# A change to a kernel

A Trainium2 kernel in Tile for eight cores. Each change is traced through the code before it is run; then its result is given, and at the end why.

## The inputs

From the reference program:

~~~python
kernel_name = 'mk_seq_preln_d1_jaxref_r2_0fa339'
~~~

The reference program's inputs, by name, type and shape, before any split over the cores:

~~~text
L0_attn_x: bfloat16 [2, 4096, 512]
L0_attn_ln_gamma: bfloat16 [512]
L0_attn_ln_beta: bfloat16 [512]
L0_attn_W_in: bfloat16 [2048, 512]
L0_attn_conv_w: bfloat16 [1024, 1, 4]
L0_attn_conv_b: bfloat16 [1024]
L0_attn_A_log: bfloat16 [1024, 16]
L0_attn_D_param: bfloat16 [1024]
L0_attn_W_xproj: bfloat16 [33, 1024]
L0_attn_W_dt: bfloat16 [1024, 33]
L0_attn_b_dt: bfloat16 [1024]
L0_attn_W_out: bfloat16 [512, 1024]
L0_ffn_cond: bfloat16 [4, 2048, 256]
L0_ffn_mask: bfloat16 [4, 2048]
L0_ffn_W_shared: bfloat16 [512, 512]
L0_ffn_W_expert: bfloat16 [512, 512]
L0_ffn_W_gate: bfloat16 [512, 7]
L0_ffn_bias: bfloat16 [512]
~~~

## The kernel

This version passes the check below. Parts that the changes do not touch are left out, as marked.

~~~python
from concourse import mybir
import concourse.bass as bass
DT = mybir.dt
ALU = mybir.AluOpType
ACTF = mybir.ActivationFunctionType
AX = mybir.AxisListType
BF = DT.bfloat16
FP = DT.float32
T = 512
NCH = 8
NS = 16
EPS = 1e-5
LIMIT = 9.9
def input_shard_spec():
    return {}
def clamped_layer(tc, ins, out):
    import contextlib
    nc = tc.nc
    V, S, G, PE = nc.vector, nc.scalar, nc.gpsimd, nc.tensor
    x_in = ins["L0_attn_x"]
    xpd = nc.dram_tensor("clamp_xp", [128, 33], FP)
    with contextlib.ExitStack() as es:
        cp = es.enter_context(tc.tile_pool(name="c_const", bufs=1))
        wk = es.enter_context(tc.tile_pool(name="c_wk", bufs=1))
        pm = es.enter_context(tc.psum_pool(name="c_ps", bufs=3))
        def load(shape, src, name):
            t = cp.tile(shape, BF, name=name)
            nc.sync.dma_start(out=t[:], in_=src)
            return t
        def f32(t, shape, name):
            r = cp.tile(shape, FP, name=name)
            V.tensor_copy(out=r[:], in_=t[:])
            return r
        idf = cp.tile([128, 128], FP, name="c_idf")
        G.memset(idf[:], 1.0)
        G.affine_select(out=idf[:], in_=idf[:], pattern=[[-1, 128]], compare_op=ALU.is_equal,
                        fill=0.0, base=0, channel_multiplier=1)
        ident = cp.tile([128, 128], BF, name="c_ident")
        V.tensor_copy(out=ident[:], in_=idf[:])
        mhalf = cp.tile([128, 1], FP, name="c_mhalf")
# ... lines 41 to 45 left out
        bdt = f32(load([128, 8], ins["L0_attn_b_dt"][:].rearrange("(m p) -> p m", p=128), "c_bdt"), [128, 8], "c_bdtf")
        dp = f32(load([128, 8], ins["L0_attn_D_param"][:].rearrange("(m p) -> p m", p=128), "c_dp"), [128, 8], "c_dpf")
        al = load([128, 8, NS], ins["L0_attn_A_log"][:].rearrange("(m p) n -> p m n", p=128), "c_al")
        wg = load([128, 4, 7], ins["L0_ffn_W_gate"][:].rearrange("(k p) e -> p k e", p=128), "c_wg")
        fb = load([128, 512], ins["L0_ffn_bias"][:].partition_broadcast(128), "c_fb")
        A = cp.tile([128, 8, NS], FP, name="c_A")
        S.activation(A[:], al[:], ACTF.Exp)
        V.tensor_scalar(out=A[:], in0=A[:], scalar1=-1.0, scalar2=None, op0=ALU.mult)
        iA = cp.tile([128, 8, NS], FP, name="c_iA")
        V.tensor_scalar(out=iA[:], in0=A[:], scalar1=1e-8, scalar2=None, op0=ALU.add)
        V.reciprocal(out=iA[:], in_=iA[:])
        def transposed(nm, src, rows, cols, name):
            nr, nk = (rows + 127) // 128, (cols + 127) // 128
            p = min(rows, 128)
            pk = min(cols, 128)
            nat = wk.tile([p, nr, cols], BF, name=f"{name}_n", tag="c_nat")
            nc.sync.dma_start(out=nat[:], in_=src.rearrange("(j p) k -> p j k", p=p))
            t = cp.tile([pk, nk, rows], BF, name=name)
            for k in range(nk):
                for j in range(nr):
                    tp = pm.tile([pk, p], BF, name="c_tp", tag="c_tp")
# ... lines 67 to 75 left out
        h = cp.tile([128, 8, NS], FP, name="c_h")
        xpre = cp.tile([128, 8, 131], FP, name="c_xpre")
        def rows_of(ps_shape, lhs, rhs, n, name):
            ps = pm.tile(ps_shape, FP, name=name, tag="c_mm")
            for k in range(n):
                PE.matmul(ps[:], lhsT=lhs(k), rhs=rhs(k), start=(k == 0), stop=(k == n - 1))
            return ps
        def norm(src, dst, sc, off):
            bst = wk.tile([128, 6], FP, name="c_bst")
            V.bn_stats(out=bst[:], in_=src[:])
            mv = wk.tile([128, 2], FP, name="c_mv")
            V.bn_aggr(out=mv[:], in_=bst[:])
            rs = wk.tile([128, 1], FP, name="c_rs")
            V.tensor_scalar(out=rs[:], in0=mv[:, 1:2], scalar1=sc, scalar2=off, op0=ALU.mult, op1=ALU.add)
            G.tensor_tensor(out=rs[:], in0=rs[:], in1=mhalf[:], op=ALU.pow)
            V.tensor_scalar(out=dst[:], in0=src[:], scalar1=mv[:, 0:1], scalar2=rs[:, 0:1], op0=ALU.subtract, op1=ALU.mult)
        def tile_of_tokens(bb, t0):
            xt = wk.tile([128, 512], BF, name="c_xt")
            nc.sync.dma_start(out=xt[:], in_=x_in[bb, bass.ds(t0, 128), :])
            xn = wk.tile([128, 512], BF, name="c_xn")
            norm(xt, xn, 1.0 + EPS, EPS * EPS)
            xnT = wk.tile([128, 4, 128], BF, name="c_xnT")
            for k in range(4):
                tp = pm.tile([128, 128], BF, name="c_tp", tag="c_tp")
                PE.transpose(out=tp[:], in_=xn[:, k * 128:(k + 1) * 128], identity=ident[:])
                V.tensor_scalar(out=xnT[:, k, :], in0=tp[:], scalar1=gam[:, k:k + 1], scalar2=bet[:, k:k + 1],
                                op0=ALU.mult, op1=ALU.add)
            zs = wk.tile([128, 8, 128], FP, name="c_zs")
            for m in range(16):
                ps = rows_of([128, 128], lambda k: wiT[:, k, m * 128:(m + 1) * 128], lambda k: xnT[:, k, :], 4, "c_pi")
                if m < 8:
                    V.tensor_copy(out=xpre[:, m, 3:131], in_=ps[:])
                else:
                    S.activation(zs[:, m - 8, :], ps[:], ACTF.Silu)
            acc = wk.tile([128, 8, 128], FP, name="c_acc")
            V.tensor_copy(out=acc[:], in_=cb[:].unsqueeze(2).to_broadcast([128, 8, 128]))
            for m in range(8):
                for k in range(4):
                    V.scalar_tensor_tensor(out=acc[:, m, :], in0=xpre[:, m, k:k + 128], scalar=cw[:, m, k:k + 1],
                                           in1=acc[:, m, :], op0=ALU.mult, op1=ALU.add)
            V.tensor_copy(out=xpre[:, :, 0:3], in_=xpre[:, :, 128:131])
            xs = wk.tile([128, 8, 128], BF, name="c_xs")
            S.activation(xs[:], acc[:], ACTF.Silu)
            ps = rows_of([128, 33], lambda k: xs[:, k, :], lambda k: wxT[:, k, :], 8, "c_px")
            xp = wk.tile([128, 33], FP, name="c_xp")
            V.tensor_copy(out=xp[:], in_=ps[:])
            nc.sync.dma_start(out=xpd[:], in_=xp[:])
            bc = wk.tile([128, 128, 33], FP, name="c_bc")
            nc.sync.dma_start(out=bc[:].rearrange("p t n -> p (t n)"),
                              in_=xpd[:].rearrange("t n -> (t n)").partition_broadcast(128))
            ps = rows_of([33, 128], lambda k: wxT[:, k, :], lambda k: xs[:, k, :], 8, "c_pq")
            xpb = wk.tile([33, 128], BF, name="c_xpb")
            V.tensor_copy(out=xpb[:], in_=ps[:])
            dtt = wk.tile([128, 8, 128], FP, name="c_dt")
            for m in range(8):
                ps = rows_of([128, 128], lambda k: wdT[:, 0, m * 128:(m + 1) * 128], lambda k: xpb[:], 1, "c_pd")
                S.activation(dtt[:, m, :], ps[:], ACTF.Softplus, bias=bdt[:, m:m + 1])
            V.tensor_scalar(out=dtt[:], in0=dtt[:], scalar1=0.001, scalar2=None, op0=ALU.add)
            y = wk.tile([128, 8, 128], FP, name="c_y")
            W = 16
            for t1 in range(0, 128, W):
                ts = slice(t1, t1 + W)
                a = wk.tile([128, W, 8, NS], FP, name="c_a", bufs=2)
                v = wk.tile([128, W, 8, NS], FP, name="c_v", bufs=2)
                def over(t):
                    return t.unsqueeze(2).to_broadcast([128, W, NS])
                def state(t):
                    return t.unsqueeze(1).to_broadcast([128, W, NS])
                for m in range(8):
                    V.tensor_tensor(out=a[:, :, m, :], in0=over(dtt[:, m, ts]), in1=state(A[:, m, :]), op=ALU.mult)
                S.activation(a[:], a[:], ACTF.Exp)
                V.tensor_scalar(out=v[:], in0=a[:], scalar1=-1.0, scalar2=1.0, op0=ALU.mult, op1=ALU.add)
                for m in range(8):
                    V.tensor_tensor(out=v[:, :, m, :], in0=v[:, :, m, :], in1=state(iA[:, m, :]), op=ALU.mult)
                    V.tensor_tensor(out=v[:, :, m, :], in0=v[:, :, m, :], in1=bc[:, ts, 1:1 + NS], op=ALU.mult)
                    V.tensor_tensor(out=v[:, :, m, :], in0=v[:, :, m, :], in1=over(xs[:, m, ts]), op=ALU.mult)
                for t in range(W):
                    V.tensor_tensor(out=a[:, t], in0=a[:, t], in1=h[:] if t == 0 else v[:, t - 1], op=ALU.mult)
                    V.tensor_tensor(out=v[:, t], in0=v[:, t], in1=a[:, t], op=ALU.add)
                    V.tensor_scalar(out=v[:, t], in0=v[:, t], scalar1=10.0, scalar2=-10.0, op0=ALU.min, op1=ALU.max)
                V.tensor_copy(out=h[:], in_=v[:, W - 1])
                for m in range(8):
                    V.tensor_tensor(out=a[:, :, m, :], in0=v[:, :, m, :], in1=bc[:, ts, 1 + NS:33], op=ALU.mult)
                    V.tensor_reduce(out=y[:, m, ts], in_=a[:, :, m, :], axis=AX.X, op=ALU.add)
            yz = wk.tile([128, 8, 128], BF, name="c_yz")
            for m in range(8):
                V.scalar_tensor_tensor(out=y[:, m, :], in0=xs[:, m, :], scalar=dp[:, m:m + 1], in1=y[:, m, :],
                                       op0=ALU.mult, op1=ALU.add)
            V.tensor_tensor(out=yz[:], in0=y[:], in1=zs[:], op=ALU.mult)
            ps = rows_of([128, 512], lambda k: yz[:, k, :], lambda k: woT[:, k, :], 8, "c_po")
            x2 = wk.tile([128, 512], FP, name="c_x2")
            V.tensor_tensor(out=x2[:], in0=ps[:], in1=xt[:], op=ALU.add)
            xf = wk.tile([128, 512], BF, name="c_xf")
            norm(x2, xf, 1.0, EPS)
            xfT = wk.tile([128, 4, 128], BF, name="c_xfT")
            for k in range(4):
                tp = pm.tile([128, 128], BF, name="c_tp", tag="c_tp")
                PE.transpose(out=tp[:], in_=xf[:, k * 128:(k + 1) * 128], identity=ident[:])
                V.tensor_copy(out=xfT[:, k, :], in_=tp[:])
            ps = rows_of([128, 7], lambda k: xfT[:, k, :], lambda k: wg[:, k, :], 4, "c_pg")
            lg = wk.tile([128, 8], FP, name="c_lg")
            V.memset(lg[:], -3.0e38)
            V.tensor_copy(out=lg[:, 0:7], in_=ps[:])
            m8 = wk.tile([128, 8], FP, name="c_m8")
            V.max(out=m8[:], in_=lg[:])
            nm = wk.tile([128, 1], FP, name="c_nm")
            V.tensor_scalar(out=nm[:], in0=m8[:, 0:1], scalar1=-1.0, scalar2=None, op0=ALU.mult)
            e2 = wk.tile([128, 2], FP, name="c_e2")
            S.activation(e2[:], m8[:, 0:2], ACTF.Exp, bias=nm[:])
            den = wk.tile([128, 1], FP, name="c_den")
            V.tensor_tensor(out=den[:], in0=e2[:, 0:1], in1=e2[:, 1:2], op=ALU.add)
            V.reciprocal(out=den[:], in_=den[:])
            V.tensor_scalar(out=e2[:], in0=e2[:], scalar1=den[:, 0:1], scalar2=None, op0=ALU.mult)
            ws = wk.tile([128, 1], FP, name="c_ws")
            V.tensor_tensor(out=ws[:], in0=e2[:, 0:1], in1=e2[:, 1:2], op=ALU.add)
            p1 = rows_of([128, 512], lambda k: xfT[:, k, :], lambda k: wsT[:, k, :], 4, "c_p1")
            V.tensor_tensor(out=x2[:], in0=p1[:], in1=x2[:], op=ALU.add)
            V.tensor_tensor(out=x2[:], in0=x2[:], in1=fb[:], op=ALU.add)
            p2 = rows_of([128, 512], lambda k: xfT[:, k, :], lambda k: weT[:, k, :], 4, "c_p2")
            ot = wk.tile([128, 512], BF, name="c_ot")
            V.scalar_tensor_tensor(out=ot[:], in0=p2[:], scalar=ws[:, 0:1], in1=x2[:], op0=ALU.mult, op1=ALU.add)
            nc.sync.dma_start(out=out[bb, bass.ds(t0, 128), :], in_=ot[:])
        for bb in range(2):
# ... lines 199 to 202 left out
def kernel(tc, ins, outs):
    nc = tc.nc
    V, S, G, PE = nc.vector, nc.scalar, nc.gpsimd, nc.tensor
# ... lines 206 to 210 left out
    xgd = [nc.dram_tensor(f"xgd{c}", [8, 128, 512], BF) for c in range(NCH)]
    cd = [nc.dram_tensor(f"cd{c}", [NS, T], BF) for c in range(NCH)]
    og = [nc.dram_tensor(f"og{c}", [8, 128, 512], BF) for c in range(NCH - 1)]
    import contextlib
    fp = tc.tile_pool(name="flag", bufs=1)
    es0 = contextlib.ExitStack()
    flag = es0.enter_context(fp).tile([1, 1], DT.int32, name="flag")
    with contextlib.ExitStack() as es:
        cp = es.enter_context(tc.tile_pool(name="const", bufs=1))
        pers = es.enter_context(tc.tile_pool(name="pers", bufs=1))
        wk = es.enter_context(tc.tile_pool(name="wk", bufs=2))
        sm = es.enter_context(tc.tile_pool(name="sm", bufs=4))
        ap_ = es.enter_context(tc.tile_pool(name="ap", bufs=10))
        gp = es.enter_context(tc.tile_pool(name="gp", bufs=3))
        psw = es.enter_context(tc.psum_pool(name="psw", bufs=3))
        psy = es.enter_context(tc.psum_pool(name="psy", bufs=2))
        psm = es.enter_context(tc.psum_pool(name="psm", bufs=3))
        rvd = [nc.dram_tensor(f"rvd{c}", [128, 8, 256], BF) for c in range(NCH - 1)]
        flags = pers.tile([1, 8, 1], FP, name="flags")
        after = nc.dram_tensor("after", [1, 8], BF)
        rlast = pers.tile([128, 8, 256], BF, name="rlast")
        recv = rvd + [rlast]
        xpd = [nc.dram_tensor(f"xpd{c}", [8, 32, T], BF) for c in range(NCH)]
        xpe = [nc.dram_tensor(f"xpe{c}", [8, 1, T], BF) for c in range(NCH)]
        es.enter_context(tc.manual_schedule(engines={mybir.EngineType.PE, mybir.EngineType.Activation,
                                                     mybir.EngineType.DVE, mybir.EngineType.Pool, mybir.EngineType.SP}))
        x0 = [wk.tile([128, 512], BF, name="x0", tag="xt", bufs=4) for j in range(4)]
        win = wk.tile([128, 4, 512], BF, name="win", tag="wnat", bufs=1)
# ... lines 239 to 243 left out
        def load(shape, src, name, eng=None, dt=BF):
            t = cp.tile(shape, dt, name=name)
            (eng or nc.sync).dma_start(out=t[:], in_=src)
            return t
        def own(nm):
            return ins[nm][bass.ds(q * 256, 256)]
        al = load([128, 2, NS], own("L0_attn_A_log").rearrange("(m p) n -> p m n", p=128), "al", nc.scalar)
        xown = [None] * 3
        for c in (1, 2):
            xown[c] = cp.tile([128, 512], BF, name=f"xown{c}")
# ... lines 254 to 258 left out
        wxp = cp.tile([33, 256], BF, name="wxp")
# ... lines 260 to 262 left out
        bdt = load([128, 2], own("L0_attn_b_dt").rearrange("(m p) -> p m", p=128), "bdt")
        dp = load([128, 2], own("L0_attn_D_param").rearrange("(m p) -> p m", p=128), "dp")
        nc.sync.dma_start(out=xown[2][:], in_=x_in[bass.ds(b, 1), bass.ds(q * 128 + 2 * T, 128), :].rearrange("o p f -> (o p) f"))
        wout = load([128, 4, 256], ins["L0_attn_W_out"][:, bass.ds(q * 256, 256)].rearrange("(j p) d -> p j d", p=128), "wout")
        wg = load([128, 4, 7], ins["L0_ffn_W_gate"][:].rearrange("(k p) e -> p k e", p=128), "wg")
        fb = load([1, 512], ins["L0_ffn_bias"][:].rearrange("(o f) -> o f", o=1), "fb")
        idf = cp.tile([128, 128], FP, name="idf")
        ident = cp.tile([128, 128], BF, name="ident")
        G.memset(idf[:], 1.0)
        G.affine_select(out=idf[:], in_=idf[:], pattern=[[-1, 128]], compare_op=ALU.is_equal,
                        fill=0.0, base=0, channel_multiplier=1)
        mhalf = cp.tile([128, 4], FP, name="mhalf")
        V.memset(mhalf[:], -0.5)
        lgs = cp.tile([128, 8], FP, name="lgs")
        V.memset(lgs[:], -3.0e38)
        mone = cp.tile([128, 1], FP, name="mone")
        V.memset(mone[:], -1.0)
        ones1 = cp.tile([1, 128], BF, name="ones1")
        V.memset(ones1[:], 1.0)
        dmat = cp.tile([128, 65], BF, name="dmat")
        V.memset(dmat[:], 0.0)
        V.tensor_copy(out=ident[:], in_=idf[:])
# ... lines 285 to 288 left out
        hm = cp.tile([128, 2], FP, name="hm")
        V.tensor_reduce(out=hm[:], in_=idf[:].rearrange("p (h r) -> p h r", h=2), axis=AX.X, op=ALU.add)
        drep = cp.tile([128, 65, NS], BF, name="drep")
        def ln_tiles(xts, res):
            n = len(xts)
            mv = sm.tile([128, 4, 2], FP, name="mv", bufs=1)
            rss = []
            for i, xt in enumerate(xts):
                bst = sm.tile([128, 6], FP, name="bst")
                V.bn_stats(out=bst[:], in_=xt[:])
                V.bn_aggr(out=mv[:, i, :], in_=bst[:])
                if i % 2:
                    vv = sm.tile([128, 2], FP, name="vv")
                    V.tensor_scalar(out=vv[:], in0=mv[:, i - 1:i + 1, 1], scalar1=1.0 + EPS, scalar2=EPS * EPS,
                                    op0=ALU.mult, op1=ALU.add)
                    rs = sm.tile([128, 2], FP, name="rs")
                    G.tensor_tensor(out=rs[:], in0=vv[:], in1=mhalf[:, 0:2], op=ALU.pow)
                    rss.append(rs)
            yield
            for i, xt in enumerate(xts):
                xn = wk.tile([128, 512], BF, name="xn")
                V.tensor_scalar(out=xn[:], in0=xt[:], scalar1=mv[:, i, 0:1], scalar2=rss[i // 2][:, i % 2:i % 2 + 1],
                                op0=ALU.subtract, op1=ALU.mult)
                tp = psm.tile([128, 4, 128], BF, name="tp", tag="mm")
                for k in range(4):
                    PE.transpose(out=tp[:, k, :], in_=xn[:, k * 128:(k + 1) * 128], identity=ident[:])
                S.copy(res[i], tp[:].rearrange("p a b -> p (a b)"))
                yield
        def f32(src, shape, name):
            t = cp.tile(shape, FP, name=name)
            V.tensor_copy(out=t[:], in_=src)
            return t
        A = cp.tile([128, 2, NS], FP, name="A")
        iA = cp.tile([128, 2, NS], FP, name="iA")
        Am = cp.tile([128, 2, NS], FP, name="Am")
        xm = pers.tile([128, NCH, 4], FP, name="xm")
        bTs = pers.tile([128, 4 * NCH, NS], BF, name="bTs")
        iAb = cp.tile([128, 2, NS], BF, name="iAb")
        iAr = cp.tile([128, 2, NS], FP, name="iAr")
        wt = cp.tile([128, 4, 4, 128], BF, name="wt")
        biasx = cp.tile([128, 4], FP, name="biasx")
        cdg = cp.tile([128, 2, 4, 128], BF, name="cdg")
        idg = cp.tile([128, 2, NS, 128], BF, name="idg")
        wxT = cp.tile([128, 2, 33], BF, name="wxT")
        sel = cp.tile([128, 32], BF, name="sel")
        selF = cp.tile([128, 32], FP, name="selF")
        wdBC = cp.tile([128, 2, 128], BF, name="wdBC")
        wd0 = cp.tile([4, 2, 128], BF, name="wd0")
        iAT = cp.tile([NS, 2, 128], BF, name="iAT")
        def prep_in():
            bps = psy.tile([128, 4], FP, name="bps", tag="yp0", bufs=1)
            for k in range(4):
                tp = psm.tile([128, 4, 128], BF, name="tp", tag="mm")
                for m in range(4):
                    PE.transpose(out=tp[:, m, :], in_=win[:, m, k * 128:(k + 1) * 128], identity=ident[:])
                wraw = wk.tile([128, 4, 128], BF, name="wraw", tag="ot", bufs=2)
                S.copy(wraw[:], tp[:])
                yield
                V.tensor_scalar(out=wt[:, k, :, :], in0=wraw[:], scalar1=gamf[:, k:k + 1], scalar2=None, op0=ALU.mult)
                for m in range(4):
                    PE.matmul(bps[:, m:m + 1], lhsT=wraw[:, m, :], rhs=bet[:, k:k + 1], start=(k == 0 and m == 0),
                              stop=(k == 3 and m == 3), skip_group_check=True)
            V.tensor_copy(out=biasx[:], in_=bps[:])
        def prep_conv():
            for m in range(2):
                for k in range(4):
                    V.tensor_scalar(out=cdg[:, m, k, :], in0=ident[:], scalar1=cwf[:, m, k:k + 1], scalar2=None, op0=ALU.mult)
            tp = psm.tile([128, 2, 34], BF, name="tpx", tag="mm")
            for m in range(2):
                PE.transpose(out=tp[:, m, 0:33], in_=wxp[:, m * 128:(m + 1) * 128], identity=ident[0:33, 0:33])
            V.tensor_copy(out=wxT[:], in_=tp[:, :, 0:33])
        def prep_A():
            S.activation(A[:], al[:], ACTF.Exp)
            V.tensor_scalar(out=A[:], in0=A[:], scalar1=-1.0, scalar2=None, op0=ALU.mult)
            V.tensor_scalar(out=iA[:], in0=A[:], scalar1=1e-8, scalar2=None, op0=ALU.add)
            V.reciprocal(out=iA[:], in_=iA[:])
            V.tensor_scalar(out=Am[:], in0=A[:], scalar1=0.001, scalar2=None, op0=ALU.mult)
            V.tensor_copy(out=iAb[:], in_=iA[:])
            V.tensor_copy(out=iAr[:], in_=iAb[:])
        def prep_x():
            V.tensor_reduce(out=selF[:], in_=idf[:].rearrange("p (r n) -> p n r", n=32), axis=AX.X, op=ALU.add)
            V.tensor_copy(out=sel[:], in_=selF[:])
            rp = wk.tile([128, 2, 132], BF, name="rep", bufs=1)
            for m in range(2):
                V.tensor_copy(out=rp[:, m, 0:128].rearrange("p (r n) -> p r n", r=4),
                              in_=wdt[:, m, 1:33].unsqueeze(1).to_broadcast([128, 4, 32]))
                V.tensor_copy(out=rp[:, m, 128:132], in_=wdt[:, m, 0:1].to_broadcast([128, 4]))
            for wid, src, dst in ((128, lambda m: rp[:, m, 0:128], wdBC), (4, lambda m: rp[:, m, 128:132], wd0),
                                  (NS, lambda m: iAb[:, m, :], iAT)):
                tp = psm.tile([wid, 2, 128], BF, name="tpw", tag="mm")
                for m in range(2):
                    PE.transpose(out=tp[:, m, :], in_=src(m), identity=ident[:])
                V.tensor_copy(out=dst[:], in_=tp[:])
        woT = cp.tile([128, 2, 512], BF, name="woT")
        wsT = cp.tile([128, 4, 512], BF, name="wsT")
        weT = cp.tile([128, 4, 512], BF, name="weT")
        carry = [cp.tile([128, NS], BF, name=f"carry{m}") for m in range(2)]
        def late_weights(m):
            for n in range(NS):
                G.tensor_scalar(out=idg[:, m, n, :], in0=ident[:], scalar1=iAr[:, m, n:n + 1], scalar2=None, op0=ALU.mult)
        def ffn_weights():
            yield 28
            for m in range(2):
                tp = psm.tile([128, 4, 128], BF, name="tp", tag="mm")
                for j in range(4):
                    PE.transpose(out=tp[:, j, :], in_=wout[:, j, m * 128:(m + 1) * 128], identity=ident[:])
                yield 29 + m
                S.copy(woT[:, m, :], tp[:].rearrange("p a b -> p (a b)"))
            for i, (nm, dst) in enumerate((("L0_ffn_W_shared", wsT), ("L0_ffn_W_expert", weT))):
                src = wk.tile([128, 4, 512], BF, name="wffn", tag="wnat", bufs=1)
                nc.sync.dma_start(out=src[:], in_=ins[nm][:].rearrange("(j p) k -> p j k", p=128))
                yield 32 + i * 9
                for k in range(4):
                    tp = psm.tile([128, 4, 128], BF, name="tp", tag="mm")
                    for j in range(4):
                        PE.transpose(out=tp[:, j, :], in_=src[:, j, k * 128:(k + 1) * 128], identity=ident[:])
                    yield 33 + i * 9 + k
                    S.copy(dst[:, k, :], tp[:].rearrange("p a b -> p (a b)"))
        cc = es.enter_context(tc.collective(
            replica_groups=[list(range(8))],
            shared_outs=[t[:] for t in recv + xgd[1:] + xpd + xpe + og + [flags, idg]], sems=4 * NCH + 1))
        sems = cc.sems
        st = [dict() for _ in range(NCH)]
        hold = [False]
        def fe0(c):
            d = st[c]
            if c < 3:
                xt = xown[c]
            else:
                xt = wk.tile([128, 512], BF, name="xt", tag="xt", bufs=4)
                nc.sync.dma_start(out=xt[:], in_=x_in[bass.ds(b, 1), bass.ds(q * 128 + c * T, 128), :].rearrange("o p f -> (o p) f"))
            yield 4
            mv = sm.tile([128, 2], FP, name="mv1")
            bst = sm.tile([128, 6], FP, name="bst")
# ... lines 423 to 426 left out
            vv = sm.tile([128, 1], FP, name="vv1")
            V.tensor_scalar(out=vv[:], in0=mv[:, 1:2], scalar1=1.0 + EPS, scalar2=EPS * EPS, op0=ALU.mult, op1=ALU.add)
            rs = sm.tile([128, 1], FP, name="rs1")
            G.tensor_tensor(out=rs[:], in0=vv[:], in1=mhalf[:, 0:1], op=ALU.pow)
            yield 12
            xn = wk.tile([128, 512], BF, name="xn")
            V.tensor_scalar(out=xn[:], in0=xt[:], scalar1=mv[:, 0:1], scalar2=rs[:, 0:1], op0=ALU.subtract, op1=ALU.mult)
            yield 13
            tp = psm.tile([128, 4, 128], BF, name="tp", tag="mm")
# ... lines 436 to 438 left out
            snd = wk.tile([128, 512], BF, name="xsnd", bufs=1)
# ... lines 440 to 443 left out
            xnT = wk.tile([128, 4, 4, 128], BF, name="xnT", bufs=2)
# ... lines 445 to 447 left out
        def in_proj_x(c, f=None):
# ... lines 449 to 451 left out
            xpre = wk.tile([128, 2, T + 3], BF, name="xpre", bufs=2)
# ... lines 453 to 457 left out
            for m in range(2):
                ps = psm.tile([128, T], FP, name="ps_in", tag="mm")
# ... lines 460 to 463 left out
                yield 2 * m + 4
                if f is not None and m == 0:
                    next(f)
                S.activation(xpre[:, m, 3:T + 3], ps[:], ACTF.Identity, bias=biasx[:, m:m + 1])
        def pre_x(c, fn=ACTF.Identity):
            d = st[c]
            yield 7
            xs = wk.tile([128, 2, T], BF, name="xs", bufs=3)
            d["xs"] = xs
            for m in range(2):
                ps = psm.tile([128, T], FP, name="ps_cv", tag="mm")
                for k in range(4):
                    PE.matmul(ps[:], lhsT=cdg[:, m, k, :], rhs=d["xpre"][:, m, k:k + T], start=(k == 0), stop=(k == 3))
                    if k == 1:
                        yield 2 * m + 8
                yield 2 * m + 9
                S.activation(xs[:, m, :], ps[:], fn, bias=cbf[:, m:m + 1])
        def pre_z(c, fn=ACTF.Identity):
            d = st[c]
            yield 15
            zs = wk.tile([128, 2, T], BF, name="zs", bufs=3)
            d["zs"] = zs
            for m in range(2):
                ps = psm.tile([128, T], FP, name="ps_z", tag="mm")
# ... lines 488 to 493 left out
        def pre_dt(c, fn=ACTF.Identity):
            d = st[c]
            yield 19
            dtt = wk.tile([128, 2, T], FP, name="dtt")
            d["dt"] = dtt
            g, gD = d["g"]
            for m in range(2):
                ps = psm.tile([128, T], FP, name="ps_dt", tag="mm")
                PE.matmul(ps[:], lhsT=wdBC[:, m, :], rhs=g[:], start=True, stop=False)
                PE.matmul(ps[:], lhsT=wd0[:, m, :], rhs=gD[:], start=False, stop=True)
                yield 20 + m
                S.activation(dtt[:, m, :], ps[:], fn, bias=bdtf[:, m:m + 1])
        def act_group(cx, cd_):
            yield 19
            if cx is not None:
                xs = st[cx]["xs"]
                S.activation(xs[:], xs[:], ACTF.Silu)
            zs = st[cd_]["zs"]
            S.activation(zs[:], zs[:], ACTF.Silu)
# ... lines 513 to 527 left out
        def silu_x(c):
            yield 5
            xs = st[c]["xs"]
            S.activation(xs[:], xs[:], ACTF.Silu)
        def xproj(c):
            d = st[c]
            yield 23
            xs = d["xs"]
            ps = psm.tile([33, T], FP, name="ps_xp", tag="mm")
            for m in range(2):
                PE.matmul(ps[:], lhsT=wxT[:, m, :], rhs=xs[:, m, :], start=(m == 0), stop=(m == 1))
            yield 24
            xpb = wk.tile([33, T], BF, name="xpb", bufs=1)
# ... lines 541 to 546 left out
            g = wk.tile([128, T], BF, name="g")
            gd = wk.tile([4, T], BF, name="gd")
# ... lines 549 to 551 left out
        def x_tr(c):
            d = st[c]
            yield 1
            xs = d["xs"]
            tp = psm.tile([128, 4, 2, 128], BF, name="tp_xT", tag="mm")
            for i in range(4):
                for m in range(2):
                    PE.transpose(out=tp[:, i, m, :], in_=xs[:, m, i * 128:(i + 1) * 128], identity=ident[:])
            yield 2
            xT = wk.tile([128, 2, 4, 2, 128], BF, name="xT", bufs=3)
# ... lines 562 to 567 left out
        def token_max(c):
            for i in range(4):
                yield 20 + i
                mj = wk.tile([128, 2, 2, 128], BF, name="mj", tag="jk", bufs=1)
                V.tensor_scalar(out=mj[:], in0=st[c]["xT"][:, :, i], scalar1=0.2785, scalar2=None, op0=ALU.max, op1=ALU.max,
                                accum_out=xm[:, c, i:i + 1])
        def fe2(c):
# ... lines 575 to 577 left out
            psc = psm.tile([NS, T], FP, name="ps_c", tag="mm")
            PE.matmul(psc[:], lhsT=sel[:, 16:32], rhs=g[:], start=True, stop=True)
            psb = psm.tile([128, 4, NS], FP, name="ps_bt", tag="mm")
            for i in range(4):
                PE.matmul(psb[:, i, :], lhsT=g[:, i * 128:(i + 1) * 128], rhs=sel[:, 0:16], start=True, stop=True,
                          skip_group_check=True)
            yield 1
            crow = wk.tile([NS, T], BF, name="crow", bufs=1)
            S.copy(crow[:], psc[:])
            nc.sync.dma_start(out=cd[c][:], in_=crow[:])
            d["crow"] = crow
            bT = bTs[:, 4 * c:4 * c + 4, :]
            S.copy(bT, psb[:])
            yield 3
            bl = wk.tile([128, NS], BF, name="bl", bufs=3)
            V.tensor_tensor(out=bl[:], in0=drep[:, 64, :], in1=bT[:, 3, :], op=ALU.mult)
            d["bl"] = bl
            bd = wk.tile([128, 4, 65, NS], BF, name="bd")
            d["bd"] = bd
            for i in range(4):
                V.tensor_tensor(out=bd[:, i], in0=drep[:], in1=bT[:, i, :].unsqueeze(1).to_broadcast([128, 65, NS]), op=ALU.mult)
                yield 4 + i
        def fe3(c):
            d = st[c]
            yield 19
            g = d["g"][0]
            psb2 = psm.tile([NS, T], FP, name="ps_b", tag="mm")
            PE.matmul(psb2[:], lhsT=sel[:, 0:16], rhs=g[:], start=True, stop=True)
            yield 22
            crow = d["crow"]
            cbp = wk.tile([NS, T], BF, name="cbp", bufs=1)
            V.tensor_tensor(out=cbp[:], in0=psb2[:], in1=crow[:], op=ALU.mult)
            xg = wk.tile([128, 2, T], BF, name="xg", bufs=3)
            d["xg"] = xg
            yield 23
            for m in range(2):
                ps = psm.tile([128, T], FP, name="ps_g", tag="mm")
                PE.matmul(ps[:], lhsT=iAT[:, m, :], rhs=cbp[:], start=True, stop=True)
                yield 26 + 2 * m
                V.scalar_tensor_tensor(out=xg[:, m, :], in0=ps[:], scalar=dpf[:, m:m + 1], in1=d["xs"][:, m, :],
                                       op0=ALU.add, op1=ALU.mult)
        def load_cbc(c, ng):
            t = wk.tile([128, 4, T], BF, name="cbc", bufs=3)
            nc.sync.dma_start(out=t[:].rearrange("p n t -> p (n t)"),
                              in_=cd[c][ng * 4:ng * 4 + 4, :].rearrange("n t -> (n t)").partition_broadcast(128))
            st[c].setdefault("cbc", {})[ng] = t
        SL = [(c, ng, m, k) for c in range(NCH) for ng in range(4) for m in range(2) for k in range(4)]
        NSL = len(SL)
        LA, LW, LAG = 9, 2, 9
        at, wps, gts, cgs = {}, {}, {}, {}
        def emit_a(s):
            c, ng, m, k = SL[s]
            n = ng * 4 + k
            a = ap_.tile([128, T], FP, name="a")
            S.activation(a[:], st[c]["dt"][:, m, :], ACTF.Exp, scale=A[:, m, n:n + 1], bias=Am[:, m, n:n + 1])
            at[s] = a
        def emit_w(s):
# ... lines 635 to 637 left out
            wp = psw.tile([128, T], FP, name="wp")
            for i in range(8):
                w = 65 if i < 7 else 64
                PE.matmul(wp[:, i * 64:i * 64 + w], lhsT=d["xT"][:, i % 2, i // 2, m, :], rhs=d["bd"][:, i // 2, 0:w, n],
                          start=(i == 0), stop=(i == 7 and c == 0), skip_group_check=True)
            if c > 0:
                p = st[c - 1]
# ... lines 645 to 648 left out
        def emit_scan(s):
# ... lines 650 to 652 left out
            if k == 0:
                gts[g] = gp.tile([128, 4, T], BF, name="gt")
            gt = gts[g]
            V.tensor_tensor_scan(out=gt[:, k, :], data0=wps.pop(s)[:], data1=at.pop(s)[:],
                                 initial=0.0, op0=ALU.add, op1=ALU.mult)
            end = c == NCH - 1 and ng == 3 and m == 1
            if k == 0:
                cgs[g] = gp.tile([128, 4, T], BF, name="cg", bufs=3)
            if k == 3 and c < NCH - 1:
                G.tensor_copy(out=carry[m][:, n - 3:n + 1], in_=gt[:, :, T - 1])
            if k % 2 or end and k == 2:
                ks = slice(k, k + 1) if end and k > 1 else slice(k - 1, k + 1)
                E = V if end else G
                E.tensor_tensor(out=cgs[g][:, ks, :], in0=gt[:, ks, :], in1=st[c]["cbc"][ng][:, ks, :], op=ALU.mult)
        def emit_y(s):
# ... lines 668 to 670 left out
            if n == 0:
                d[("yp", m)] = psy.tile([128, T], FP, name=f"yp{m}", bufs=1)
                if m == 0:
                    d["yz"] = wk.tile([128, 2, T], BF, name="yz")
            yp = d[("yp", m)]
            if n == 4:
                PE.matmul(yp[:], lhsT=ident[:], rhs=d["xg"][:, m, :], start=False, stop=False)
            PE.matmul(yp[:], lhsT=idg[:, m, n, :], rhs=cgs[s // 4][:, k, :], start=(n == 0), stop=(n == NS - 1))
            if n == NS - 1:
                def fin():
                    V.tensor_tensor(out=d["yz"][:, m, :], in0=yp[:], in1=d["zs"][:, m, :], op=ALU.mult)
                later.append([0 if c == NCH - 1 else 2, fin])
        def keep_warm(n):
            wm = psm.tile([128, 512], FP, name="wm", tag="mm")
            for i in range(n):
                PE.matmul(wm[:], lhsT=ident[:], rhs=wsT[:, 0, :], start=True, stop=True)
        later = []
        def run_later(all_=False):
            for e in list(later):
                e[0] -= 1
                if e[0] < 0 or all_:
                    later.remove(e)
                    e[1]()
        def be(c):
# ... lines 695 to 697 left out
            def E(n, k=9):
                return n - k if c == NCH - 3 else n
            xr = wk.tile([128, 512], BF, name="xr", bufs=2)
# ... lines 701 to 703 left out
            snd = wk.tile([128, 8, 4, 64], BF, name="snd", tag="wnat", bufs=1)
            pso = []
            if last:
                for j in range(4):
                    pso.append(psm.tile([128, T], FP, name="ps_o", tag="mm") if j > 1 else psw.tile([128, T], FP, name="wp"))
                    PE.matmul(pso[j][:], lhsT=woT[:, 0, j * 128:(j + 1) * 128], rhs=d["yz"][:, 0, :], start=True, stop=False)
            for j in range(4):
                ps = pso[j] if last else psm.tile([128, T], FP, name="ps_o", tag="mm")
                for m in range(int(last), 2):
                    PE.matmul(ps[:], lhsT=woT[:, m, j * 128:(j + 1) * 128], rhs=d["yz"][:, m, :], start=(m == 0), stop=(m == 1))
                yield 13 + j
                (V.tensor_copy if last and j % 2 else S.copy)(snd[:, :, j, :], ps[:].rearrange("p (s t) -> p s t", s=8))
            if last:
                keep_warm(10)
# ... lines 718 to 723 left out
            elif fast:
                rt = wk.tile([128, 8, 256], BF, name="rt", bufs=1)
                nc.sync.dma_start(out=rt[:], in_=recv[c][:])
            else:
                rt = wk.tile([128, 16, 2, 64], BF, name="rt", bufs=1)
# ... lines 729 to 731 left out
            ps = psm.tile([128, 512], FP, name="ps_x2", tag="mm")
            PE.matmul(ps[:], lhsT=ident[:], rhs=xr[:], start=True, stop=False, skip_group_check=True)
            for r in range(4):
                for j in range(4):
                    if not fast:
                        PE.matmul(ps[:, j * 128:(j + 1) * 128], lhsT=rt[:, r * 4 + j].rearrange("p h t -> p (h t)"), rhs=ident[:],
                                  start=False, stop=(r == 3 and j == 3), skip_group_check=True)
                        continue
                    for h in range(2):
                        PE.matmul(ps[h * 64:(h + 1) * 64, j * 128:(j + 1) * 128], lhsT=rt[:, h * 4 + r, j * 64:(j + 1) * 64], rhs=ident[:],
                                  start=False, stop=(h == 1 and r == 3 and j == 3), skip_group_check=True)
                yield 23 + r // 2 if fast else E(30, 6) + r
            x2 = wk.tile([128, 512], FP, name="x2", bufs=1)
            SE = V if fast else G
            nmu = sm.tile([128, 1], FP, name="nmu")
            rs = sm.tile([128, 1], FP, name="rs2")
            vv = sm.tile([128, 1], FP, name="vv2")
            xf = wk.tile([128, 512], BF, name="xf", bufs=1)
            yield 24 if fast else E(34)
            if fast:
                bst = sm.tile([128, 6], FP, name="bst")
                mv = sm.tile([128, 2], FP, name="mv1")
                V.bn_stats(out=bst[:], in_=ps[:])
                S.copy(x2[:], ps[:])
                V.bn_aggr(out=mv[:], in_=bst[:])
                V.tensor_scalar(out=vv[:], in0=mv[:, 1:2], scalar1=EPS, scalar2=None, op0=ALU.add)
                G.tensor_tensor(out=rs[:], in0=vv[:], in1=mhalf[:, 0:1], op=ALU.pow)
                yield 26
                V.tensor_scalar(out=xf[:], in0=x2[:], scalar1=mv[:, 0:1], scalar2=rs[:, 0:1], op0=ALU.subtract, op1=ALU.mult)
            else:
                s1 = sm.tile([128, 1], FP, name="s1")
# ... lines 763 to 766 left out
                jk = wk.tile([128, 512], BF, name="jk", bufs=1)
                s2 = sm.tile([128, 1], FP, name="s2")
                S.activation(jk[:], x2[:], ACTF.Square, bias=nmu[:], accum_out=s2[:])
                yield E(39)
                G.tensor_scalar(out=vv[:], in0=s2[:], scalar1=1.0 / 512, scalar2=EPS, op0=ALU.mult, op1=ALU.add)
                G.tensor_tensor(out=rs[:], in0=vv[:], in1=mhalf[:, 0:1], op=ALU.pow)
                G.tensor_scalar(out=xf[:], in0=x2[:], scalar1=nmu[:, 0:1], scalar2=rs[:, 0:1], op0=ALU.add, op1=ALU.mult)
            yield 27 if fast else E(42)
            if last:
                keep_warm(5)
            tp = psm.tile([128, 4, 128], BF, name="tp", tag="mm")
# ... lines 778 to 780 left out
            xfT = wk.tile([128, 4, 128], BF, name="xfT", bufs=1)
            S.copy(xfT[:], tp[:])
            yield 28 if fast else E(45)
            pg = psm.tile([128, 7], FP, name="ps_gate", tag="mm")
# ... lines 785 to 789 left out
            def shared():
                p1 = psm.tile([128, 512], FP, name="ps_sh", tag="mm")
                for k in range(4):
                    PE.matmul(p1[:], lhsT=xfT[:, k, :], rhs=wsT[:, k, :], start=(k == 0), stop=False)
                    if k == 1:
                        yield 28 if fast else E(55)
                PE.matmul(p1[:], lhsT=ones1[:], rhs=fb[:], start=False, stop=True)
                d["p1"] = p1
# ... lines 798 to 801 left out
            m8 = sm.tile([128, 8], FP, name="m8")
            V.max(out=m8[:], in_=lg[:])
            nm = sm.tile([128, 1], FP, name="nm")
            SE.tensor_scalar(out=nm[:], in0=m8[:, 0:1], scalar1=-1.0, scalar2=None, op0=ALU.mult)
            yield 29 if fast else E(50)
            e2 = sm.tile([128, 2], FP, name="e2")
# ... lines 808 to 812 left out
            sh = wk.tile([128, 512], FP, name="sh", bufs=1)
            S.copy(sh[:], d["p1"][:])
            yield 29 if fast else E(57)
            p2 = psm.tile([128, 512], FP, name="ps_ex", tag="mm")
# ... lines 817 to 821 left out
            den = sm.tile([128, 1], FP, name="den")
            SE.tensor_tensor(out=den[:], in0=e2[:, 0:1], in1=e2[:, 1:2], op=ALU.add)
            if fast:
                V.reciprocal(out=den[:], in_=den[:])
            else:
                G.tensor_tensor(out=den[:], in0=den[:], in1=mone[:], op=ALU.pow)
            ew = sm.tile([128, 2], FP, name="ew")
            SE.tensor_scalar(out=ew[:], in0=e2[:], scalar1=den[:, 0:1], scalar2=None, op0=ALU.mult)
            wsum = sm.tile([128, 1], FP, name="wsum")
            SE.tensor_tensor(out=wsum[:], in0=ew[:, 0:1], in1=ew[:, 1:2], op=ALU.add)
            SE.tensor_tensor(out=sh[:], in0=sh[:], in1=x2[:], op=ALU.add)
            yield 40 if fast else E(64)
            ot = wk.tile([128, 512], BF, name="ot")
            V.scalar_tensor_tensor(out=ot[:], in0=p2[:], scalar=wsum[:, 0:1], in1=sh[:], op0=ALU.mult, op1=ALU.add)
            if last:
                og7 = idg[:].rearrange("p m n d -> p (m n d)").rearrange("p (r f) -> p r f", r=8)
# ... lines 838 to 851 left out
        def run(g):
            for _ in g:
                pass
        xnT0 = wk.tile([128, 4, 4, 128], BF, name="xnT", bufs=2)
# ... lines 856 to 859 left out
        tbl = sm.tile([128, 1], FP, name="tbl", bufs=1)
        S.activation(tbl[:], mone[:], ACTF.Exp)
        wm = psm.tile([128, 128], FP, name="wm0", tag="mm")
# ... lines 863 to 866 left out
        pi = prep_in()
        for k in range(4):
            next(pi)
            next(ln0)
        run(pi)
        run(ln0)
        cwf = f32(cw[:], [128, 2, 4], "cwf")
        cbf = f32(cb[:], [128, 2], "cbf")
        prep_conv()
        prep_A()
        S.activation(tbl[:], mone[:], ACTF.Silu)
        run(in_proj_x(0))
        for k in range(4):
            next(f1)
        run(pre_x(0, ACTF.Silu))
        bdtf = f32(bdt[:], [128, 2], "bdtf")
        dpf = f32(dp[:], [128, 2], "dpf")
        for k in range(4):
            next(f2)
        prep_x()
        V.tensor_copy(out=drep[:], in_=dmat[:].unsqueeze(2).to_broadcast([128, 65, NS]))
        xp0 = xproj(0)
        for k in range(3):
            next(xp0)
        late_weights(0)
        run(pre_z(0, ACTF.Silu))
        run(x_tr(0))
        S.activation(tbl[:], mone[:], ACTF.Softplus)
        next(f1)
        next(f1)
        run(xp0)
        fe20 = fe2(0)
        for k in range(4):
# ... lines 900 to 916 left out
        def step(s):
            for e in list(streams):
                while e[0] <= s:
                    try:
                        e[0] = e[2] + next(e[1])
                    except StopIteration:
                        streams.remove(e)
                        break
        def start(g, base):
            streams.append([base + next(g), g, base])
        def bound():
            yield 2
            tp = psm.tile([NS, 2, 128], FP, name="ps_ia", tag="mm")
            for m in range(2):
                PE.transpose(out=tp[:, m, :], in_=iA[:, m, :], identity=idf[:])
            yield 3
            im = sm.tile([NS, 1], FP, name="im")
            V.tensor_reduce(out=im[:], in_=tp[:].rearrange("p a b -> p (a b)"), axis=AX.X, op=ALU.min)
            dg = sm.tile([NS, NS], FP, name="dg")
            V.tensor_scalar(out=dg[:], in0=idf[0:NS, 0:NS], scalar1=im[:, 0:1], scalar2=-1.0, op0=ALU.mult, op1=ALU.mult)
            o16 = sm.tile([NS, 128], FP, name="o16", bufs=1)
            V.memset(o16[:], 1.0)
            yield 4
            pr = psm.tile([128, NS], FP, name="ps_ir", tag="mm")
            PE.matmul(pr[:], lhsT=o16[:], rhs=dg[:], start=True, stop=True)
            yield 5
            ir = sm.tile([128, NS], FP, name="ir", bufs=1)
            V.tensor_copy(out=ir[:], in_=pr[:])
            bm = sm.tile([128, NCH, 4], FP, name="bm", bufs=1)
            ba = wk.tile([128, NCH * 4, NS], BF, name="ba", tag="jk", bufs=1)
            G.tensor_tensor(out=ba[:], in0=bTs[:], in1=ir[:].unsqueeze(1).to_broadcast([128, NCH * 4, NS]), op=ALU.mult)
            yield 10
            V.tensor_reduce(out=bm[:].rearrange("p a b -> p (a b)"), in_=ba[:], axis=AX.X, op=ALU.max, apply_absolute_value=True)
            V.tensor_tensor(out=bm[:], in0=bm[:], in1=xm[:], op=ALU.mult)
            mx = sm.tile([128, 1], FP, name="mx")
            V.tensor_reduce(out=mx[:], in_=bm[:].rearrange("p a b -> p (a b)"), axis=AX.X, op=ALU.max)
            yield 15
            tq = psm.tile([1, 128], FP, name="ps_mx", tag="mm")
            PE.transpose(out=tq[:], in_=mx[:], identity=idf[:])
            yield 16
            m1 = sm.tile([1, 1], FP, name="m1")
# ... lines 958 to 964 left out
        for c in range(NCH):
            B = c * 32
# ... lines 967 to 998 left out
            for j in range(32):
                s = B + j
                while next_w < NSL and next_w <= s + LW and (next_w // 32 == c or j >= 32 - LW):
                    emit_w(next_w)
                    next_w += 1
                while next_a < NSL and next_a <= s + min(LA, 2 + s // 2) and "dtok" in st[SL[next_a][0]] and not hold[0]:
                    emit_a(next_a)
                    next_a += 1
# ... lines 1007 to 1009 left out
                if s >= NSL - 14:
                    keep_warm(1)
                if (j % 8 == 6 and s > 8 and s != 22) or s == 25:
                    nxt = 4 if s == 25 else c * 4 + j // 8 + 2
                    if nxt < NCH * 4:
# ... lines 1015 to 1031 left out
~~~

## The check

Each version is built for the chip and then run in the instruction-level simulator with its race detector on. The run must end, and the outputs must be finite and agree with the reference within bounds. A version can fail by a data race, a semaphore race, a deadlock, NaN or inf, wrong values, a read of memory that it has not written, or a refusal by the build. The simulator fills memory that was never written with NaN and refuses most reads of bytes that still belong to an earlier tile. Tile gives a tile its slot at its first write; tiles of one tag take their slots in the order in which the code first writes them, while other ready work may be reordered; a deadlock over slots is found when the kernel is built.

## Change 1, to the kernel above

~~~diff
--- before.py
+++ after.py
@@ -323,7 +323,7 @@
         Am = cp.tile([128, 2, NS], FP, name="Am")
         xm = pers.tile([128, NCH, 4], FP, name="xm")
         bTs = pers.tile([128, 4 * NCH, NS], BF, name="bTs")
-        iAb = cp.tile([128, 2, NS], BF, name="iAb")
+        iAb = cp.tile([128, 2, NS + 1], BF, name="iAb")
         iAr = cp.tile([128, 2, NS], FP, name="iAr")
         wt = cp.tile([128, 4, 4, 128], BF, name="wt")
         biasx = cp.tile([128, 4], FP, name="biasx")
@@ -334,7 +334,8 @@
         selF = cp.tile([128, 32], FP, name="selF")
         wdBC = cp.tile([128, 2, 128], BF, name="wdBC")
         wd0 = cp.tile([4, 2, 128], BF, name="wd0")
-        iAT = cp.tile([NS, 2, 128], BF, name="iAT")
+        iAT = cp.tile([NS + 1, 2, 128], BF, name="iAT")
+        cbp = cp.tile([NS + 1, T], BF, name="cbp")
         def prep_in():
             bps = psy.tile([128, 4], FP, name="bps", tag="yp0", bufs=1)
             for k in range(4):
@@ -363,8 +364,9 @@
             V.tensor_scalar(out=iA[:], in0=A[:], scalar1=1e-8, scalar2=None, op0=ALU.add)
             V.reciprocal(out=iA[:], in_=iA[:])
             V.tensor_scalar(out=Am[:], in0=A[:], scalar1=0.001, scalar2=None, op0=ALU.mult)
-            V.tensor_copy(out=iAb[:], in_=iA[:])
-            V.tensor_copy(out=iAr[:], in_=iAb[:])
+            V.tensor_copy(out=iAb[:, :, 0:NS], in_=iA[:])
+            V.tensor_copy(out=iAb[:, :, NS], in_=dp[:])
+            V.tensor_copy(out=iAr[:], in_=iAb[:, :, 0:NS])
         def prep_x():
             V.tensor_reduce(out=selF[:], in_=idf[:].rearrange("p (r n) -> p n r", n=32), axis=AX.X, op=ALU.add)
             V.tensor_copy(out=sel[:], in_=selF[:])
@@ -374,7 +376,7 @@
                               in_=wdt[:, m, 1:33].unsqueeze(1).to_broadcast([128, 4, 32]))
                 V.tensor_copy(out=rp[:, m, 128:132], in_=wdt[:, m, 0:1].to_broadcast([128, 4]))
             for wid, src, dst in ((128, lambda m: rp[:, m, 0:128], wdBC), (4, lambda m: rp[:, m, 128:132], wd0),
-                                  (NS, lambda m: iAb[:, m, :], iAT)):
+                                  (NS + 1, lambda m: iAb[:, m, :], iAT)):
                 tp = psm.tile([wid, 2, 128], BF, name="tpw", tag="mm")
                 for m in range(2):
                     PE.transpose(out=tp[:, m, :], in_=src(m), identity=ident[:])
@@ -397,12 +399,12 @@
             for i, (nm, dst) in enumerate((("L0_ffn_W_shared", wsT), ("L0_ffn_W_expert", weT))):
                 src = wk.tile([128, 4, 512], BF, name="wffn", tag="wnat", bufs=1)
                 nc.sync.dma_start(out=src[:], in_=ins[nm][:].rearrange("(j p) k -> p j k", p=128))
-                yield 32 + i * 9
+                yield 32 + i * 28
                 for k in range(4):
                     tp = psm.tile([128, 4, 128], BF, name="tp", tag="mm")
                     for j in range(4):
                         PE.transpose(out=tp[:, j, :], in_=src[:, j, k * 128:(k + 1) * 128], identity=ident[:])
-                    yield 33 + i * 9 + k
+                    yield (33 + 2 * k, 60 + 4 * k)[i]
                     S.copy(dst[:, k, :], tp[:].rearrange("p a b -> p (a b)"))
         cc = es.enter_context(tc.collective(
             replica_groups=[list(range(8))],
@@ -594,9 +596,9 @@
             d["bl"] = bl
             bd = wk.tile([128, 4, 65, NS], BF, name="bd")
             d["bd"] = bd
-            for i in range(4):
-                V.tensor_tensor(out=bd[:, i], in0=drep[:], in1=bT[:, i, :].unsqueeze(1).to_broadcast([128, 65, NS]), op=ALU.mult)
-                yield 4 + i
+            for i in (3, 0, 1, 2):
+                (G if i == 3 and c else V).tensor_tensor(out=bd[:, i], in0=drep[:], in1=bT[:, i, :].unsqueeze(1).to_broadcast([128, 65, NS]), op=ALU.mult)
+                yield 4 + (i + 1) % 4
         def fe3(c):
             d = st[c]
             yield 19
@@ -605,8 +607,7 @@
             PE.matmul(psb2[:], lhsT=sel[:, 0:16], rhs=g[:], start=True, stop=True)
             yield 22
             crow = d["crow"]
-            cbp = wk.tile([NS, T], BF, name="cbp", bufs=1)
-            V.tensor_tensor(out=cbp[:], in0=psb2[:], in1=crow[:], op=ALU.mult)
+            V.tensor_tensor(out=cbp[0:NS, :], in0=psb2[:], in1=crow[:], op=ALU.mult)
             xg = wk.tile([128, 2, T], BF, name="xg", bufs=3)
             d["xg"] = xg
             yield 23
@@ -614,8 +615,7 @@
                 ps = psm.tile([128, T], FP, name="ps_g", tag="mm")
                 PE.matmul(ps[:], lhsT=iAT[:, m, :], rhs=cbp[:], start=True, stop=True)
                 yield 26 + 2 * m
-                V.scalar_tensor_tensor(out=xg[:, m, :], in0=ps[:], scalar=dpf[:, m:m + 1], in1=d["xs"][:, m, :],
-                                       op0=ALU.add, op1=ALU.mult)
+                V.tensor_tensor(out=xg[:, m, :], in0=ps[:], in1=d["xs"][:, m, :], op=ALU.mult)
         def load_cbc(c, ng):
             t = wk.tile([128, 4, T], BF, name="cbc", bufs=3)
             nc.sync.dma_start(out=t[:].rearrange("p n t -> p (n t)"),
@@ -880,7 +880,7 @@
             next(f1)
         run(pre_x(0, ACTF.Silu))
         bdtf = f32(bdt[:], [128, 2], "bdtf")
-        dpf = f32(dp[:], [128, 2], "dpf")
+        V.memset(cbp[:], 1.0)
         for k in range(4):
             next(f2)
         prep_x()
~~~

### Trace

1. The diff, hunk by hunk.
   - `iAb` grows from [128, 2, 16] to [128, 2, 17] bf16.
   - `iAT` grows to 17 partitions. `cbp` becomes a [17, 512] bf16 tile of pool `cp`.
   - `prep_A` writes columns 0:16 from `iA` and column 16 from `dp`, and reads 0:16 back into `iAr`.
   - `prep_x` transposes 17 columns into a 17-partition PSUM tile (tag "mm").
   - `ffn_weights` gets new yields for the two `wffn` tiles (tag "wnat", bufs=1) and their transposes.
   - `fe2` fills `bd` in the order 3, 0, 1, 2, with i = 3 on G for c > 0.
   - `fe3` writes `cbp[0:NS, :]`, and `xg` becomes a plain product.
   - `dpf` goes, and `V.memset(cbp[:], 1.0)` takes its line.

2. Does `iAb` have every column written before it is read? `iAb[:, :, 0:NS]` is [128, 2, 16], like `iA`. `iAb[:, :, NS]` is [128, 2], like `dp`, which a DMA loads well above `prep_A()`. `prep_x()` is called later, so all 17 columns exist when `iAb[:, m, :]` is transposed. For m = 1 the operand starts 34 bytes into the row. The Trainium skill's SBUF page asks for element alignment, which for bf16 is 2 bytes. Legal.

3. Is the 17-row transpose legal? Input [128, 17], output `tp[:, m, :]` [17, 128], 256 bytes per m. The PSUM page warns that a 2-byte transpose writes pairs. Each run here has 128 elements and starts at byte 0 or 256, so every pair is an aligned word. The copy to `iAT` covers [17, 2, 128] on both sides.

4. Is row 16 of `cbp` one at each matmul? The memset covers rows 0 to 16 from partition 0, after `pre_x(0)` and before any `fe3` is started in the printed lines. `fe3` rewrites rows 0:16 only, from `psb2` [16, 512] and `crow` [16, 512], so one tensor input is in PSUM. The matmul has K = 17 on both operands and adds `D * 1` to each column. `xg` is then (sum + D) * xs, as before. `dp` is bf16 already, so D is not rounded again. The printed lines use `dpf` nowhere else. The next chunk's write waits for both matmuls, which precede it in program order. Values hold.

5. Space: `cbp` moves 1024 bytes from `wk` to `cp`, and `iAb` grows by 4 bytes per partition while the 8-byte `dpf` goes. Growth is negligible.

6. Does the reordered `bd` loop leave a part unwritten? Yields are 4 + (4 % 4) = 4 for i = 3, then 5, 6, 7 for i = 0, 1, 2, the old sequence. `emit_w` reads all four `i // 2` slices, so it needs the whole loop in either order. The G multiply has SBUF operands only (`drep`, `bT`, `bd`). Its first write of the `bd` slot sits where V's was, and its waits point to earlier instructions. The V and PE neighbours are ordered by dependency. Nothing fails here.

7. Now `ffn_weights`, the order for tag "wnat". The tag has one slot, used by `win`, the shared `src`, the expert `src`, and `snd` of every `be`. The generator's base is in left-out lines, but `woT` bounds it. `woT` is written at base + 29 and base + 30, and `be(0)` reads it in its output projection.

8. When does `be(0)` run? `d["yz"]` for c = 0 is created by `emit_y` and finished through `later` with a delay of 2 after n = 15. With LAG = 9, slice 31 reaches `emit_y` about step 40, and `fin` comes about step 42 or 43. `be` copies to `snd` after `yield 13 + j`. A base of 32 gives step 45 for j = 0, just after `yz`; a base of 0 would precede `yz`. For c = 5, `E(64)` is 55, and base 192 gives 247, just inside the 256 steps. The printed numbers thus put `be(c)` at base 32 * (c + 1). `woT` being ready then puts `ffn_weights` at a base near 0.

9. Before the change, by steps at base 0: shared `src` yields 32, then 33 to 36. The expert DMA is emitted on resuming at 36. Transposes k = 0 to 3 are emitted at 41, 42, 43 and 44. `snd` of `be(0)` is first written at 45. Every reader of expert `src` therefore precedes `snd` by one step.

10. After the change: shared `src` yields 32, then 33, 35, 37, 39. The expert DMA is still emitted right after the last shared copy, at 39, since the `yield 60` stands after `dma_start`. Transposes are emitted at 60 (k = 0), 60 again (k = 1, because the yield after k = 0 is also 60), 64 (k = 2) and 68 (k = 3). The last copy is at 72. Is any "wnat" tile first written between 39 and 68? Yes: `S.copy(snd[:, :, 0, :], ...)` at 45 for `be(0)`.

11. Can that copy proceed? `snd` needs the single slot, which expert `src` took at 39. The slot is released only after the k = 3 transposes, emitted at 68. The schedule is manual for PE, Activation, DVE, Pool and SP, so ACT keeps the written order and stands at the `snd` copy. Could PE reach step 68 without ACT? Between 45 and 68 PE issues `emit_w` for many slices into `wp` (bufs=3). Each is freed by a V scan that needs `at[s]`, an ACT exponential. `emit_a` leads by at most LA = 9 slices, so ones needed before step 68 are queued behind the stuck copy. PSUM tag "mm", with 3 buffers, also needs ACT evacuations. So PE waits for V, V for ACT, ACT for PE.

12. Is the weights' own deadline a separate fault? Expert weights are first used in `be(0)` after `E(57)`, step 89, and `weT` ends at 72. That closes, but not the slot order.

13. Weighing: the D row, the 17-row operands and the `bd` order close. The one fault is the slot cycle on "wnat", the same on every schedule given the inferred bases. It is met while the kernel is built, before any value exists. The remaining doubt is the unseen `start(...)` bases. The forecast is a deadlock.

Verdict before the run: it deadlocks (chance of passing: 7 in 100).

### Result

The version deadlocked.

~~~text
concourse.bass_interp.DeadlockException: Deadlock detected!
Tile snd_1617 (needed by I-1643, InstTensorCopy from kernel.py::715) is waiting for a slot of tag 'wnat' of pool 'wk' (bufs=1); all of that tag's slots are held by wffn_1503.
Tile ps_o_1668 (needed by I-1669, InstMatmult from kernel.py::713) is waiting for a slot of tag 'mm' of pool 'psm' (bufs=3); all of that tag's slots are held by ps_o_1618, ps_o_1644, tp_1638.
If the tiles on a line above must be live at the same time, raise bufs= for their tag or give some of them another tag.
Core 0, ins I-1663, InstActivation from kernel.py::632 deadlocked waiting for instruction I-1643, InstTensorCopy from kernel.py::715 to start in instruction I-1663
Core 0, ins I-1665, InstTensorCopy from kernel.py::442 deadlocked waiting for instruction I-1663, InstActivation from kernel.py::632 to start in instruction I-1665
Core 0, ins I-1666, InstRemoteDMABroadcastHostgenTriggerAnt from kernel.py::443 deadlocked waiting for instruction I-1665, InstTensorCopy from kernel.py::442 to complete in instruction I-1666
Core 0, ins I-1667, InstTensorCopy from kernel.py::715 deadlocked waiting for instruction I-1665, InstTensorCopy from kernel.py::442 to start in instruction I-1667
Core 0, ins I-1670, InstMatmult from kernel.py::713 deadlocked waiting for instruction I-1669, InstMatmult from kernel.py::713 to start in instruction I-1670
Core 0, ins I-1674, InstMatmult from kernel.py::678 deadlocked waiting for instruction I-1670, InstMatmult from kernel.py::713 to start in instruction I-1674
Core 0, ins I-1676, InstMatmult from kernel.py::641 deadlocked waiting for instruction I-1674, InstMatmult from kernel.py::678 to start in instruction I-1676
Core 0, ins I-1677, InstMatmult from kernel.py::641 deadlocked waiting for instruction I-1676, InstMatmult from kernel.py::641 to start in instruction I-1677
[cut]
~~~

## Trying a fix

Step 11 found this cycle: `snd_1617`, for the copy I-1643 at line 715, waits for the single `wnat` slot that `wffn_1503` holds. Expert transposes must all precede step 45. Restoring only the expert yields does that, needs no SBUF, and keeps the wider shared spacing.

~~~diff
--- before.py
+++ after.py
@@ -400,10 +400,10 @@
                 src = wk.tile([128, 4, 512], BF, name="wffn", tag="wnat", bufs=1)
                 nc.sync.dma_start(out=src[:], in_=ins[nm][:].rearrange("(j p) k -> p j k", p=128))
-                yield 32 + i * 28
+                yield 32 + i * 9
                 for k in range(4):
                     tp = psm.tile([128, 4, 128], BF, name="tp", tag="mm")
                     for j in range(4):
                         PE.transpose(out=tp[:, j, :], in_=src[:, j, k * 128:(k + 1) * 128], identity=ident[:])
-                    yield (33 + 2 * k, 60 + 4 * k)[i]
+                    yield (33 + 2 * k, 42 + k)[i]
                     S.copy(dst[:, k, :], tp[:].rearrange("p a b -> p (a b)"))
         cc = es.enter_context(tc.collective(
~~~

At the traced base of 0, the expert load is emitted at 39 and its transposes at 41, 42, 43 and 44, so the slot's last reader precedes the `snd` copy at 45. No bytes are added. Each expert `tp` is held for one step, as before the change. The shared ones are held for up to two, ahead of the output projection. The left-out bases and a fault hidden in the `cbp` or Pool `bd` edits remain; a pass is likely. Chance of passing: 88 in 100.

The patched version passed the check.

The pass confirms that the expert yields caused the slot cycle; the steps rest on bases in left-out lines, and no chip ran the patched version. It cures the fault, giving up the later, wider spaced expert transposes. "Expert transposes must all precede step 45" is too strong: first writing the tile after the four `snd` copies, or a tag of its own if SBUF allows, would break the cycle too. The `cbp` and `bd` hunks were not tested alone.

## Why change 1 failed

The deciding rule is that the one slot of "wnat" is taken in the written order of first writes and passes on only after the holder's last reader. It comes from the stated check and the message. Before the change these lines were protected because the last expert transposes were written at 44, ahead of the first `snd` copy at 45, with the bases that the trace inferred as likely.

On a chip. The build stops while the instructions are being ordered, so no program exists and nothing reaches a chip.

The trace in hindsight. The forecast was right. Steps 10 and 11 decided it. Step 9 is false in "precedes `snd` by one step": the transposes at 41, 42, 43 and 44 lead by four, three, two and one. Steps 7 and 8 inferred the stream bases, which are set in left-out lines, from the printed yields; the named tiles support the order, not the exact bases. Step 11 put the `wp` chain first; the message shows PE held earlier, at the first matmul of the third `ps_o` tile in step 46, by the "mm" shortage that step also named. The patched version keeps the 17-row operands and the `bd` order, so its pass bears out steps 2 to 6 for the check.

To carry over. When yields of a generator are moved in a hand-written schedule, list every tile of each one-slot tag with the step of its first write and of its last reader, and look for another tile of that tag that is first written in between. Where there is one, check that the holder's last reader does not wait, through engine order, data or slots, for work that stands behind that write.
